# A change to a kernel

A Trainium2 kernel in Tile. Each change is traced through the code before it is run; then its result is given, and at the end why.

## The inputs

The reference program's inputs, by name, type and shape:

~~~text
x: float32 [32, 512, 256]
adj: float32 [512, 512]
L0_gnn_W1: float32 [512, 256]
L0_gnn_b1: float32 [256]
L0_gnn_W2: float32 [256, 1]
L0_gnn_b2: float32 [1]
L0_gnn_Wa: float32 [256, 256]
L0_gnn_ba: float32 [256]
L0_gnn_Wm: float32 [256, 256]
L0_gnn_bm: float32 [256]
L0_gnn_beta1: float32 []
L0_gnn_beta2: float32 []
L0_gnn_beta3: float32 []
L1_gnn_W: float32 [256, 256]
L1_gnn_b: float32 [256]
L2_gnn_W1: float32 [256, 256]
L2_gnn_W2: float32 [256]
L2_gnn_b2: float32 [1]
L2_gnn_bias2: float32 [256]
L3_gnn_W1: float32 [512, 256]
L3_gnn_b1: float32 [256]
L3_gnn_W2: float32 [256, 1]
L3_gnn_b2: float32 [1]
L3_gnn_Wa: float32 [256, 256]
L3_gnn_ba: float32 [256]
L3_gnn_Wm: float32 [256, 256]
L3_gnn_bm: float32 [256]
L3_gnn_beta1: float32 []
L3_gnn_beta2: float32 []
L3_gnn_beta3: float32 []
~~~

## The kernel

This version passes the check below. Lines that stand in the diff are not repeated here, as marked.

~~~python
from contextlib import ExitStack
import concourse.bass as bass
import concourse.tile as tile
from concourse import mybir
# ... lines 5 to 10 stand in the diff
PSUM = bass.MemoryType.PSUM
P = 128
N = 512
D = 256
# ... lines 15 to 127 stand in the diff
            ks = slice(kc * P, (kc + 1) * P)
            pu = psum()
            mm(nc, pu, [(w["W1"][:, c, ks], hT[:, c, :]) for c in range(DC)])
            nc.scalar.activation(puT[:, kc, :], pu, AF.Identity, bias=w["b1"][:, kc, :])
            pv = psum()
            mm(nc, pv, [(w["W1"][:, DC + c, ks], hT[:, c, :]) for c in range(DC)])
            nc.vector.tensor_copy(pvT[:, kc, :], pv)
# ... lines 135 to 146 stand in the diff
                    for j in range(P // G):
                        u = uc * P + j * G + t
                        scalar = puT[:, kc, u : u + 1]
                        if turn % 3 == 2:
                            nc.scalar.activation(hid[:, j, :], pvT[:, kc, :], AF.Relu, bias=scalar)
                        else:
                            nc.vector.tensor_scalar(hid[:, j, :], pvT[:, kc, :], scalar, 0.0, ALU.add, ALU.max)
                        turn += 1
                    for j in range(P // G):
                        nc.tensor.matmul(
                            s[j * G : (j + 1) * G, :],
                            w["slide"][:, kc, G - 1 - t : 2 * G - 1 - t],
                            hid[:, j, :],
                            start=(t == 0 and kc == 0),
# ... lines 161 to 167 stand in the diff
            mm(nc, pa, [(h[:, r, c * P : (c + 1) * P], SA[:, r, :]) for r in range(NC)])
            nc.vector.tensor_copy(aT[:, c, :], pa)
        for vc in range(NC):
            vs = slice(vc * P, (vc + 1) * P)
            pz = psum(D)
            mm(
                nc,
# ... lines 175 to 262 stand in the diff
    + [f"L0_gnn_{n}" for n in _GNN]
    + ["L1_gnn_W", "L1_gnn_b", "L2_gnn_W1", "L2_gnn_W2", "L2_gnn_b2", "L2_gnn_bias2"]
    + [f"L3_gnn_{n}" for n in _GNN]
)
_OUT = ((32, 512, 256), "float32")
def kernel(**inputs):
    import numpy as _np
    import concourse.bacc as _bacc
    import concourse.tile as _tile
    from concourse import mybir as _mybir
    from concourse.bass_utils import run_bass_kernel_spmd as _run
    nc = _bacc.Bacc("TRN2", target_bir_lowering=False, num_devices=1)
    arrays, args = {}, {}
    for name in _INS:
        v = _np.ascontiguousarray(_np.atleast_1d(inputs[name]))
        arrays[f"in_{name}_dram"] = v
        args[name] = nc.dram_tensor(f"in_{name}_dram", v.shape, _mybir.dt.from_np(v.dtype), kind="ExternalInput").ap()
    shape, dtype = _OUT
    out = nc.dram_tensor("out_0_dram", shape, _mybir.dt.from_np(_np.dtype(dtype)), kind="ExternalOutput").ap()
    with _tile.TileContext(nc) as tc:
        adj_seq_kernel(tc, args, out)
    r = _run(nc, [arrays], core_ids=[0])
    return r.results[0]["out_0_dram"]
~~~

## The check

Each version is built for the chip and then run in the instruction-level simulator with its race detector on. The run must end, and the outputs must be finite and agree with the reference within bounds. A version can fail by a data race, a semaphore race, a deadlock, NaN or inf, wrong values, a read of memory that it has not written, or a refusal by the build. The simulator fills memory that was never written with NaN and refuses most reads of bytes that still belong to an earlier tile. Tile gives a tile its slot at its first write; tiles of one tag take their slots in the order in which the code first writes them, while other ready work may be reordered; a deadlock over slots is found when the kernel is built. The race detector takes semaphore waits and drains, with what follows from them, as order. Queue order serves between TensorE's matmuls and transposes, except in the row-tile case below; on another engine it does not order a compute instruction's write after an earlier compute instruction's read, whatever the distance. It also counts as data races, when nothing orders them, two engines on one PSUM bank and 32-partition quadrant, reads included; two matmuls from different row tiles of one tiling mode into one bank and quadrant; and two Pool instructions in which different Q7 cores both read or both write the same 16 partitions, the cores being counted from each operand's start partition. A wait on an engine's compute instruction covers its earlier compute instructions. Most reads of SBUF or PSUM bytes last written under another tensor's name are refused, padding included.

## Change 1, to the kernel above

~~~diff
--- before.py
+++ after.py
@@ -5,6 +5,7 @@
 from concourse.masks import make_identity
 from concourse._compat import with_exitstack
 F32 = mybir.dt.float32
+I32 = mybir.dt.int32
 AF = mybir.ActivationFunctionType
 ALU = mybir.AluOpType
 AX = mybir.AxisListType
@@ -15,113 +16,494 @@
 NC = N // P
 DC = D // P
 G = 32
-PER_ITER = 2
+PER_ITER = 8
+H = P // 2
+def full(uc, vc):
+    return 3 if uc == vc else 2
+def blocks(uc):
+    found, chunks, at = [], [], 0
+    for a in range(0, NC, 2):
+        na, nb = full(uc, a), full(uc, a + 1)
+        found.append((a, at, na * P + H))
+        found.append((a + 1, at + na * P + H, nb * P + H))
+        chunks += [(a, None)] * na + [(a, a + 1)] + [(a + 1, None)] * nb
+        at += (na + nb + 1) * P
+    return found, chunks
+EC = len(blocks(0)[1])
+W = EC * P
 def mm(nc, out, pairs):
     for n, (lhsT, rhs) in enumerate(pairs):
         nc.tensor.matmul(out, lhsT, rhs, start=(n == 0), stop=(n == len(pairs) - 1))
+class Model:
+    def __init__(self, ctx, tc, a):
+        nc = self.nc = tc.nc
+        self.tc, self.a = tc, a
+        const = self.const = ctx.enter_context(tc.tile_pool(name="const", bufs=1))
+        self.ident = const.tile([P, P], F32, name="ident")
+        make_identity(nc, self.ident)
+        self.ones_row = const.tile([1, P], F32, name="ones_row")
+        nc.vector.memset(self.ones_row, 1.0)
+        self.adj = const.tile([P, NC, N], F32, name="adj")
+        for c in range(NC):
+            nc.sync.dma_start(self.adj[:, c, :], a["adj"][c * P : (c + 1) * P, :])
+        with tc.tile_pool(name="temp", bufs=1) as self.temp:
+            self.g0 = self.gnn_weights("L0_gnn")
+            self.g3 = self.gnn_weights("L3_gnn")
+        self.others()
+    def bcast(self, name, n, pool=None):
+        t = (pool or self.const).tile([P, n], F32, name=f"bc_{name}")
+        self.nc.gpsimd.dma_start(t, self.a[name].partition_broadcast(P))
+        return t
+    def load(self, name, shape, view, pool=None):
+        t = (pool or self.const).tile(shape, F32, name=f"w_{name}")
+        self.nc.scalar.dma_start(t, view)
+        return t
+    def column(self, name):
+        t = self.const.tile([P, DC, 1], F32, name=f"col_{name}")
+        self.nc.gpsimd.dma_start(t, self.a[name].rearrange("(c p o) -> p c o", p=P, o=1))
+        return t
+    def gnn_weights(self, L):
+        nc, a, const = self.nc, self.a, self.const
+        w = {"L": L}
+        w["W1"] = self.load(f"{L}_W1", [P, 2 * DC, D], a[f"{L}_W1"].rearrange("(c p) k -> p c k", p=P))
+        w["b1bc"] = self.bcast(f"{L}_b1", D)
+        w["W2bc"] = const.tile([P, D], F32, name=f"{L}_W2bc")
+        nc.gpsimd.dma_start(w["W2bc"], a[f"{L}_W2"].rearrange("k o -> (k o)").partition_broadcast(P))
+        w["b2"] = self.bcast(f"{L}_b2", 1)
+        w["nb2"] = const.tile([P, 1], F32, name=f"{L}_nb2")
+        nc.vector.tensor_scalar(w["nb2"], w["b2"], -1.0, None, ALU.mult)
+        beta = {n: self.bcast(f"{L}_beta{n}", 1) for n in (1, 2, 3)}
+        w["beta1"] = beta[1]
+        w["bcol"] = const.tile([P, DC, 1], F32, name=f"{L}_bcol")
+        w["bbc"] = const.tile([P, D], F32, name=f"{L}_bbc")
+        for key, n, bias in (("Wa", 2, "ba"), ("Wm", 3, "bm")):
+            t = self.load(f"{L}_{key}", [P, DC, D], a[f"{L}_{key}"].rearrange("(c p) e -> p c e", p=P))
+            nc.vector.tensor_scalar(t, t, beta[n], None, ALU.mult)
+            w[key] = t
+            col, bc = self.column(f"{L}_{bias}"), self.bcast(f"{L}_{bias}", D, self.temp)
+            if n == 2:
+                nc.vector.tensor_scalar(w["bcol"], col, beta[n], None, ALU.mult)
+                nc.vector.tensor_scalar(w["bbc"], bc, beta[n], None, ALU.mult)
+            else:
+                nc.vector.scalar_tensor_tensor(w["bcol"], col, beta[n], w["bcol"], ALU.mult, ALU.add)
+                nc.vector.scalar_tensor_tensor(w["bbc"], bc, beta[n], w["bbc"], ALU.mult, ALU.add)
+        return w
+    def others(self):
+        nc, a, const = self.nc, self.a, self.const
+        self.b_1 = self.column("L1_gnn_b")
+        w2 = self.column("L2_gnn_W2")
+        b2 = self.bcast("L2_gnn_b2", 1)
+        self.bias2 = self.column("L2_gnn_bias2")
+        self.twob2 = const.tile([P, 1], F32, name="twob2")
+        nc.vector.tensor_scalar(self.twob2, b2, 2.0, None, ALU.mult)
+        self.WT_1 = const.tile([P, DC, D], F32, name="WT_1")
+        self.WT_2 = const.tile([P, DC, D + 1], F32, name="WT_2")
+        self.q_bc = const.tile([P, DC, P], F32, name="q_bc")
+        self.adjT_dram = self.tc.dram_tile([P, NC, N], F32, name="adjT_dram")
+        with self.tc.tile_pool(name="prep", bufs=2, space=PSUM) as prep, self.tc.tile_pool(name="raw", bufs=1) as raw:
+            adjT = raw.tile([P, NC, N], F32, name="adjT")
+            W1_1 = self.load("L1_gnn_W", [P, DC, D], a["L1_gnn_W"].rearrange("(c p) d -> p c d", p=P), raw)
+            W1_2 = self.load("L2_gnn_W1", [P, DC, D], a["L2_gnn_W1"].rearrange("(c p) i -> p c i", p=P), raw)
+            for c in range(NC):
+                pt = prep.tile([P, N], F32, name="pt")
+                for r in range(NC):
+                    nc.tensor.transpose(pt[:, r * P : (r + 1) * P], self.adj[:, r, c * P : (c + 1) * P], self.ident)
+                nc.vector.tensor_copy(adjT[:, c, :], pt)
+            nc.sync.dma_start(self.adjT_dram, adjT)
+            for src, dst in ((W1_1, self.WT_1), (W1_2, self.WT_2)):
+                for c in range(DC):
+                    pt = prep.tile([P, N], F32, name="pt")
+                    for r in range(DC):
+                        nc.tensor.transpose(pt[:, r * P : (r + 1) * P], src[:, r, c * P : (c + 1) * P], self.ident)
+                    nc.vector.tensor_copy(dst[:, c, 0:D], pt[:, 0:D])
+            for c in range(DC):
+                pq = prep.tile([P, 1], F32, name="pq")
+                mm(nc, pq, [(W1_2[:, r, c * P : (c + 1) * P], w2[:, r, :]) for r in range(DC)])
+                nc.vector.tensor_copy(self.WT_2[:, c, D : D + 1], pq)
+                nc.vector.tensor_copy(self.q_bc[:, c, :], self.WT_2[:, c, D : D + 1].to_broadcast([P, P]))
+class Counts:
+    def __init__(self, m):
+        nc, tc, const = m.nc, m.tc, m.const
+        self.count = const.tile([P, NC, NC], F32, name="count")
+        self.before = const.tile([P, P], F32, name="before")
+        self.excess = const.tile([1, 1], I32, name="excess")
+        nc.gpsimd.memset(self.before, 1.0)
+        nc.gpsimd.affine_select(self.before, self.before, [[1, P]], ALU.is_gt, 0.0, 0, -1)
+        with tc.tile_pool(name="c_sb", bufs=2) as sb, tc.tile_pool(name="c_ps", bufs=1, space=PSUM) as ps:
+            ones_col = sb.tile([P, 1], F32, name="ones_col")
+            nc.vector.memset(ones_col, 1.0)
+            caps = sb.tile([1, NC, NC], F32, name="caps")
+            for uc in range(NC):
+                for vc, _, width in blocks(uc)[0]:
+                    nc.gpsimd.memset(caps[:, uc, vc : vc + 1], float(width))
+            for c in range(NC):
+                mask = sb.tile([P, N], F32, name="mask")
+                nc.vector.tensor_scalar(mask, m.adj[:, c, :], 0.0, None, ALU.not_equal)
+                nc.vector.tensor_reduce(self.count[:, c, :], mask.rearrange("p (c v) -> p c v", c=NC), AX.X, ALU.add)
+            flat = "p a b -> p (a b)"
+            pc = ps.tile([1, NC * NC], F32, name="pc")
+            nc.tensor.matmul(pc, ones_col, self.count.rearrange(flat), start=True, stop=True)
+            over = sb.tile([1, NC * NC], F32, name="over")
+            nc.vector.tensor_tensor(over, pc, caps.rearrange(flat), ALU.subtract)
+            most = sb.tile([1, 1], F32, name="most")
+            nc.vector.tensor_reduce(most, over, AX.X, ALU.max)
+            nc.vector.tensor_copy(self.excess, most)
+class Edges:
+    def __init__(self, ctx, m, counts):
+        nc, tc = m.nc, m.tc
+        const = ctx.enter_context(tc.tile_pool(name="edges", bufs=1))
+        self.GU = const.tile([P, NC, W], F32, name="GU")
+        self.GV = const.tile([P, NC, W], F32, name="GV")
+        self.GUT = const.tile([P, NC, EC, P], F32, name="GUT")
+        self.GVA = const.tile([P, NC, EC, P], F32, name="GVA")
+        before, count = counts.before, counts.count
+        with ExitStack() as sub:
+            one = sub.enter_context(tc.tile_pool(name="e_one", bufs=1))
+            tmp = sub.enter_context(tc.tile_pool(name="e_tmp", bufs=2))
+            ps = sub.enter_context(tc.tile_pool(name="e_ps", bufs=8, space=PSUM))
+            def psum():
+                return ps.tile([P, N], F32, name="e_pst", tag="e_pst")
+            col = one.tile([P, W + 1], F32, name="col")
+            nc.gpsimd.iota(col, [[1, W + 1]], 0, 0, allow_small_or_imprecise_dtypes=True)
+            row = one.tile([P, EC], F32, name="row")
+            nc.gpsimd.iota(row, [[P, EC]], 1, 1, allow_small_or_imprecise_dtypes=True)
+            base = one.tile([1, NC, N], F32, name="base")
+            offset = one.tile([P, NC, NC], F32, name="offset")
+            for uc in range(NC):
+                for vc, at, width in blocks(uc)[0]:
+                    nc.gpsimd.memset(offset[:, uc, vc : vc + 1], float(at))
+                    nc.gpsimd.memset(base[:, uc, vc * P : (vc + 1) * P], float(at + 1))
+            maskT = one.tile([P, NC, N], F32, name="maskT")
+            nc.sync.dma_start(maskT, m.adjT_dram)
+            for c in range(NC):
+                nc.vector.tensor_scalar(maskT[:, c, :], maskT[:, c, :], 0.0, None, ALU.not_equal)
+            first = one.tile([P, NC, NC], F32, name="first")
+            end = one.tile([P, NC, NC], F32, name="end")
+            flat = "p a b -> p (a b)"
+            pf = psum()
+            nc.tensor.matmul(pf[:, 0 : NC * NC], before, count.rearrange(flat), start=True, stop=True)
+            nc.vector.tensor_tensor(first.rearrange(flat), pf[:, 0 : NC * NC], offset.rearrange(flat), ALU.add)
+            nc.vector.tensor_tensor(end, first, count, ALU.add)
+            for uc in range(NC):
+                found, chunks = blocks(uc)
+                slot = tmp.tile([P, N], F32, name="slot")
+                pp = psum()
+                for vc in range(NC):
+                    vs = slice(vc * P, (vc + 1) * P)
+                    pairs = [
+                        (before, count[:, uc, vc : vc + 1].to_broadcast([P, P])),
+                        (m.ones_row, base[:, uc, vs]),
+                        (maskT[:, vc, uc * P : (uc + 1) * P], before),
+                    ]
+                    mm(nc, pp[:, vs], pairs)
+                nc.vector.scalar_tensor_tensor(slot, m.adj[:, uc, :], 0.0, pp, ALU.not_equal, ALU.mult)
+                for vc, at, width in found:
+                    cols = slice(at, at + width)
+                    t = tmp.tile([P, 4 * P], F32, name="from_first")
+                    nc.vector.tensor_scalar(t[:, 0:width], col[:, cols], first[:, uc, vc : vc + 1], None, ALU.is_ge)
+                    nc.vector.scalar_tensor_tensor(
+                        self.GU[:, uc, cols], col[:, cols], end[:, uc, vc : vc + 1], t[:, 0:width], ALU.is_lt, ALU.mult
+                    )
+                    pv = psum()
+                    nc.tensor.matmul(
+                        pv[:, 0:width], slot[:, vc * P : (vc + 1) * P], self.GU[:, uc, cols], start=True, stop=True
+                    )
+                    nc.vector.tensor_tensor(
+                        self.GV[:, uc, cols], pv[:, 0:width], col[:, at + 1 : at + width + 1], ALU.is_equal
+                    )
+                for c0 in range(0, EC, NC):
+                    n = min(NC, EC - c0)
+                    pt, pe, pa = psum(), psum(), psum()
+                    for k in range(n):
+                        c, ks = c0 + k, slice(k * P, (k + 1) * P)
+                        gu = self.GU[:, uc, c * P : (c + 1) * P]
+                        nc.tensor.transpose(pt[:, ks], gu, m.ident)
+                        va, vb = chunks[c]
+                        for out, src in ((pe, slot), (pa, m.adj[:, uc, :])):
+                            if vb is None:
+                                nc.tensor.matmul(out[:, ks], gu, src[:, va * P : (va + 1) * P], start=True, stop=True)
+                            else:
+                                for h, v in ((0, va), (1, vb)):
+                                    nc.tensor.matmul(
+                                        out[h * H : (h + 1) * H, ks],
+                                        gu[:, h * H : (h + 1) * H],
+                                        src[:, v * P : (v + 1) * P],
+                                        start=True,
+                                        stop=True,
+                                    )
+                    nc.scalar.copy(self.GUT[:, uc, c0 : c0 + n, :], pt[:, 0 : n * P].rearrange("p (c u) -> p c u", c=n))
+                    is_at = tmp.tile([P, NC, P], F32, name="is_at")
+                    nc.vector.tensor_tensor(
+                        is_at[:, 0:n, :],
+                        pe[:, 0 : n * P].rearrange("p (c v) -> p c v", c=n),
+                        row[:, c0 : c0 + n].unsqueeze(2).to_broadcast([P, n, P]),
+                        ALU.is_equal,
+                    )
+                    nc.vector.tensor_tensor(
+                        self.GVA[:, uc, c0 : c0 + n, :],
+                        pa[:, 0 : n * P].rearrange("p (c v) -> p c v", c=n),
+                        is_at[:, 0:n, :],
+                        ALU.mult,
+                    )
+class Gnn:
+    def __init__(self, m, e, w, act, small, gat, ps):
+        self.m, self.e, self.w = m, e, w
+        self.act, self.small, self.gat, self.ps = act, small, gat, ps
+    def psum(self):
+        return self.ps.tile([P, N], F32, name="pst", tag="pst")
+    def start(self, h, hT):
+        nc, m, w = self.m.nc, self.m, self.w
+        self.puv = self.act.tile([P, NC, 2 * D], F32, name="puv")
+        self.hWa = self.act.tile([P, NC, D], F32, name="hWa")
+        self.mhT = self.act.tile([P, DC, N], F32, name="mhT")
+        for c in range(NC):
+            cs = slice(c * P, (c + 1) * P)
+            pp = self.psum()
+            mm(nc, pp, [(hT[:, d, cs], w["W1"][:, d :: DC, :]) for d in range(DC)])
+            nc.vector.tensor_tensor(self.puv[:, c, 0:D], pp[:, 0:D], w["b1bc"], ALU.add)
+            nc.scalar.copy(self.puv[:, c, D:], pp[:, D:])
+        for c in range(0, NC, 2):
+            pp = self.psum()
+            for k in range(2):
+                cs = slice((c + k) * P, (c + k + 1) * P)
+                mm(nc, pp[:, k * D : (k + 1) * D], [(hT[:, d, cs], w["Wa"][:, d, :]) for d in range(DC)])
+            nc.scalar.copy(self.hWa[:, c : c + 2, :], pp.rearrange("p (c d) -> p c d", c=2))
+        for c in range(DC):
+            pm = self.psum()
+            mm(nc, pm, [(h[:, r, c * P : (c + 1) * P], m.adj[:, r, :]) for r in range(NC)])
+            nc.vector.tensor_tensor(self.mhT[:, c, :], pm, hT[:, c, :], ALU.mult)
+    def gather(self, uc, s, S):
+        nc, e, w, puv = self.m.nc, self.e, self.w, self.puv
+        _, chunks = blocks(uc)
+        for c0 in range(0, EC, 2):
+            n = min(2, EC - c0)
+            pg = self.gat.tile([P, 2, D], F32, name="pg")
+            for k in range(n):
+                c = c0 + k
+                gu, gv = (g[:, uc, c * P : (c + 1) * P] for g in (e.GU, e.GV))
+                va, vb = chunks[c]
+                ends = [(slice(0, P), va)] if vb is None else [(slice(0, H), va), (slice(H, P), vb)]
+                for r, v in ends:
+                    nc.tensor.matmul(pg[r, k, :], gv[:, r], puv[:, v, D:], start=True, stop=False, skip_group_check=True)
+                nc.tensor.matmul(pg[:, k, :], gu, puv[:, uc, 0:D], start=False, stop=True, skip_group_check=True)
+            for k in range(n):
+                junk = self.small.tile([P, D], F32, name="junk")
+                at = s[:, uc, c0 + k : c0 + k + 1]
+                nc.vector.scalar_tensor_tensor(junk, pg[:, k, :], 0.0, w["W2bc"], ALU.max, ALU.mult, accum_out=at)
+        nc.scalar.activation(S[:, uc, :], s[:, uc, :], AF.Exp, bias=w["nb2"], scale=-1.0)
+        nc.vector.tensor_scalar(S[:, uc, :], S[:, uc, :], 1.0, None, ALU.add)
+        nc.vector.reciprocal(S[:, uc, :], S[:, uc, :])
+    def scatter(self, uc, S, SA):
+        nc, e = self.m.nc, self.e
+        _, chunks = blocks(uc)
+        ge = self.small.tile([P, EC, P], F32, name="ge")
+        nc.gpsimd.tensor_tensor(ge, e.GVA[:, uc, :, :], S[:, uc, :].unsqueeze(2).to_broadcast([P, EC, P]), ALU.mult)
+        sa = self.act.tile([P, NC, P], F32, name="SA", bufs=6)
+        banks = self.psum(), self.psum()
+        for vc in range(NC):
+            parts = [(c, slice(0, P)) for c, vs in enumerate(chunks) if vs == (vc, None)]
+            parts += [(c, slice(0, H)) for c, vs in enumerate(chunks) if vs[1] and vs[0] == vc]
+            parts += [(c, slice(H, P)) for c, vs in enumerate(chunks) if vs[1] == vc]
+            to = banks[vc % 2][:, vc // 2 * P : (vc // 2 + 1) * P]
+            mm(nc, to, [(e.GUT[r, uc, c, :], ge[r, c, :]) for c, r in parts])
+        for b in range(2):
+            nc.scalar.copy(sa[:, b::2, :], banks[b][:, 0 : NC // 2 * P].rearrange("p (c v) -> p c v", v=P))
+        sa = sa.rearrange("p c v -> p (c v)")
+        SA.append(sa)
+    def edges(self):
+        s = self.small.tile([P, NC, EC], F32, name="s")
+        S = self.small.tile([P, NC, EC], F32, name="S")
+        SA = []
+        for uc in range(NC):
+            self.gather(uc, s, S)
+            if uc:
+                self.scatter(uc - 1, S, SA)
+        self.scatter(NC - 1, S, SA)
+        return SA
+def pools(ctx, tc, names):
+    return [ctx.enter_context(tc.tile_pool(name=n, bufs=b, space=s)) if s else ctx.enter_context(tc.tile_pool(name=n, bufs=b)) for n, b, s in names]
+def by_node(t):
+    return t.rearrange("p (c d) -> p c d", c=NC)
 @with_exitstack
-def adj_seq_kernel(ctx: ExitStack, tc: tile.TileContext, a: dict, out: bass.AP):
-    nc = tc.nc
-    x = a["x"]
-    B = x.shape[0]
-    const = ctx.enter_context(tc.tile_pool(name="const", bufs=1))
-    ident = const.tile([P, P], F32, name="ident")
-    make_identity(nc, ident)
-    ones_row = const.tile([1, P], F32, name="ones_row")
-    nc.vector.memset(ones_row, 1.0)
-    adj = const.tile([P, NC, N], F32, name="adj")
-    for c in range(NC):
-        nc.sync.dma_start(adj[:, c, :], a["adj"][c * P : (c + 1) * P, :])
-    adjT = const.tile([P, NC, N], F32, name="adjT")
-    def bcast(name, n):
-        t = const.tile([P, n], F32, name=f"bc_{name}")
-        nc.gpsimd.dma_start(t, a[name].partition_broadcast(P))
-        return t
-    def load(name, shape, view):
-        t = const.tile(shape, F32, name=f"w_{name}")
-        nc.scalar.dma_start(t, view)
-        return t
-    def row(name):
-        t = const.tile([1, D], F32, name=f"row_{name}")
-        nc.gpsimd.dma_start(t, a[name].partition_broadcast(1))
-        return t
-    def prepare_gnn(L):
-        w = {}
-        w["W1"] = load(f"{L}_W1", [P, 2 * DC, D], a[f"{L}_W1"].rearrange("(c p) k -> p c k", p=P))
-        b1 = const.tile([P, DC, 1], F32, name=f"{L}_b1c")
-        nc.gpsimd.dma_start(b1, a[f"{L}_b1"].rearrange("(c p o) -> p c o", p=P, o=1))
-        w["b1"] = b1
-        slide = const.tile([P, DC, 2 * G - 1], F32, name=f"{L}_slide")
+def layer0(ctx, m, e, xr, zs, B):
+    nc, tc, w = m.nc, m.tc, m.g0
+    act, small, gat, ps = pools(ctx, tc, [("act0", 2, None), ("small0", 2, None), ("gat0", 3, PSUM), ("ps0", 5, PSUM)])
+    def one(i):
+        g = Gnn(m, e, w, act, small, gat, ps)
+        h = act.tile([P, NC, D], F32, name="h")
+        nc.sync.dma_start(h, xr[i].rearrange("b p c d -> p (b c) d"))
+        hT = act.tile([P, DC, N], F32, name="hT")
+        for c in range(DC):
+            pt = g.psum()
+            for r in range(NC):
+                nc.tensor.transpose(pt[:, r * P : (r + 1) * P], h[:, r, c * P : (c + 1) * P], m.ident)
+            nc.scalar.copy(hT[:, c, :], pt)
+        g.start(h, hT)
+        SA = g.edges()
+        for c in range(DC):
+            cs = slice(c * P, (c + 1) * P)
+            pz = g.psum()
+            pairs = [(w["Wm"][:, d, cs], g.mhT[:, d, :]) for d in range(DC)]
+            mm(nc, pz, pairs + [(g.hWa[:, r, cs], SA[r]) for r in range(NC)])
+            nc.scalar.activation(hT[:, c, :], hT[:, c, :], AF.Identity, bias=w["bcol"][:, c, :], scale=w["beta1"])
+            nc.vector.tensor_tensor(hT[:, c, :], hT[:, c, :], pz, ALU.add)
+        nc.sync.dma_start(zs[i].rearrange("b p c n -> p (b c) n"), hT)
+    with tc.For_i(0, B, PER_ITER) as i:
+        for k in range(PER_ITER):
+            one(bass.ds(i + k, 1))
+@with_exitstack
+def layers12(ctx, m, zs, x2s, x2Ts, B):
+    nc, tc = m.nc, m.tc
+    act, small, ps = pools(ctx, tc, [("act1", 2, None), ("small1", 2, None), ("ps1", 8, PSUM)])
+    adjT = ctx.enter_context(tc.tile_pool(name="adjT1", bufs=1)).tile([P, NC, N], F32, name="adjT")
+    nc.sync.dma_start(adjT, m.adjT_dram)
+    def psum():
+        return ps.tile([P, N], F32, name="pst", tag="pst")
+    def one(i):
+        zT = act.tile([P, DC, N], F32, name="zT")
+        nc.sync.dma_start(zT, zs[i].rearrange("b p c n -> p (b c) n"))
+        zW = act.tile([P, NC, D], F32, name="zW")
+        for c in range(0, NC, 2):
+            pw = psum()
+            for k in range(2):
+                cs = slice((c + k) * P, (c + k + 1) * P)
+                mm(nc, pw[:, k * D : (k + 1) * D], [(zT[:, d, cs], m.WT_1[:, d, :]) for d in range(DC)])
+            nc.scalar.copy(zW[:, c : c + 2, :], pw.rearrange("p (c d) -> p c d", c=2))
+        yT = act.tile([P, DC, N], F32, name="yT")
+        for c in range(DC):
+            py = psum()
+            mm(nc, py, [(zW[:, r, c * P : (c + 1) * P], adjT[:, r, :]) for r in range(NC)])
+            nc.scalar.activation(yT[:, c, :], py, AF.Relu, bias=m.b_1[:, c, :])
+            nc.vector.tensor_tensor(yT[:, c, :], yT[:, c, :], zT[:, c, :], ALU.add)
+        f1 = small.tile([P, N], F32, name="f1")
+        pf = psum()
+        mm(nc, pf, [(m.q_bc[:, c, :], yT[:, c, :]) for c in range(DC)])
+        nc.scalar.copy(f1, pf)
+        feats = act.tile([P, NC, D], F32, name="feats")
+        fcol = small.tile([P, NC, 1], F32, name="fcol")
+        for c in range(NC):
+            pn = psum()
+            mm(nc, pn[:, 0 : D + 1], [(yT[:, r, c * P : (c + 1) * P], m.WT_2[:, r, :]) for r in range(DC)])
+            nc.scalar.copy(feats[:, c, :], pn[:, 0:D])
+            nc.vector.tensor_scalar(fcol[:, c, :], pn[:, D : D + 1], m.twob2, None, ALU.add)
+        eT = act.tile([P, NC, N], F32, name="eT")
+        for ic in range(NC):
+            t = small.tile([P, N], F32, name="logit")
+            nc.vector.tensor_scalar(t, f1, fcol[:, ic, :], None, ALU.add)
+            nc.vector.scalar_tensor_tensor(t, t, 0.01, t, ALU.mult, ALU.max)
+            mx = small.tile([P, 1], F32, name="mx")
+            nc.vector.tensor_tensor_reduce(t, t, m.adj[:, ic, :], 1.0, -3.0e38, ALU.add, ALU.max, mx)
+            nmx = small.tile([P, 1], F32, name="nmx")
+            nc.vector.tensor_scalar(nmx, mx, -1.0, None, ALU.mult)
+            total = small.tile([P, 1], F32, name="total")
+            ex = small.tile([P, N], F32, name="ex")
+            nc.scalar.activation(ex, t, AF.Exp, bias=nmx, accum_out=total)
+            rs = small.tile([P, 1], F32, name="rs")
+            nc.vector.reciprocal(rs, total)
+            scale = small.tile([P, P], F32, name="scale")
+            nc.vector.tensor_scalar(scale, m.ident, rs, None, ALU.mult)
+            pt = psum()
+            for jc in range(NC):
+                js = slice(jc * P, (jc + 1) * P)
+                nc.tensor.matmul(pt[:, js], ex[:, js], scale, start=True, stop=True)
+            nc.scalar.copy(eT[:, :, ic * P : (ic + 1) * P], pt.rearrange("p (j i) -> p j i", j=NC))
+        x2 = act.tile([P, NC, D], F32, name="x2")
+        for c in range(DC):
+            cs = slice(c * P, (c + 1) * P)
+            pv = psum()
+            mm(nc, pv, [(feats[:, jc, cs], eT[:, jc, :]) for jc in range(NC)])
+            nc.vector.scalar_tensor_tensor(yT[:, c, :], pv, m.bias2[:, c, :], yT[:, c, :], ALU.add, ALU.add)
+        for c in range(0, NC, 2):
+            pt = psum()
+            for k in range(2):
+                for d in range(DC):
+                    at = k * D + d * P
+                    nc.tensor.transpose(pt[:, at : at + P], yT[:, d, (c + k) * P : (c + k + 1) * P], m.ident)
+            nc.scalar.copy(x2[:, c : c + 2, :], pt.rearrange("p (c d) -> p c d", c=2))
+        nc.sync.dma_start(x2Ts[i].rearrange("b p c n -> p (b c) n"), yT)
+        nc.sync.dma_start(x2s[i].rearrange("b p c d -> p (b c) d"), x2)
+    with tc.For_i(0, B, PER_ITER) as i:
+        for k in range(PER_ITER):
+            one(bass.ds(i + k, 1))
+@with_exitstack
+def layer3(ctx, m, e, x2s, x2Ts, outr, B):
+    nc, tc, w = m.nc, m.tc, m.g3
+    act, small, gat, ps = pools(ctx, tc, [("act3", 2, None), ("small3", 2, None), ("gat3", 3, PSUM), ("ps3", 5, PSUM)])
+    def one(i):
+        g = Gnn(m, e, w, act, small, gat, ps)
+        h = act.tile([P, NC, D], F32, name="h")
+        nc.sync.dma_start(h, x2s[i].rearrange("b p c d -> p (b c) d"))
+        hT = act.tile([P, DC, N], F32, name="hT")
+        nc.scalar.dma_start(hT, x2Ts[i].rearrange("b p c n -> p (b c) n"))
+        g.start(h, hT)
+        for c in range(NC):
+            nc.vector.scalar_tensor_tensor(h[:, c, :], h[:, c, :], w["beta1"], w["bbc"], ALU.mult, ALU.add)
+        SA = g.edges()
+        o = act.tile([P, NC, D], F32, name="o")
+        for c in range(0, NC, 2):
+            pz = g.psum()
+            for k in range(2):
+                cs = slice((c + k) * P, (c + k + 1) * P)
+                pairs = [(g.mhT[:, d, cs], w["Wm"][:, d, :]) for d in range(DC)]
+                mm(nc, pz[:, k * D : (k + 1) * D], pairs + [(SA[r][:, cs], g.hWa[:, r, :]) for r in range(NC)])
+            nc.vector.tensor_tensor(o[:, c : c + 2, :], pz.rearrange("p (c d) -> p c d", c=2), h[:, c : c + 2, :], ALU.add)
+        nc.sync.dma_start(outr[i].rearrange("b p c d -> p (b c) d"), o)
+    with tc.For_i(0, B, PER_ITER) as i:
+        for k in range(PER_ITER):
+            one(bass.ds(i + k, 1))
+@with_exitstack
+def sparse_path(ctx, m, counts, xr, outr, B):
+    e = Edges(ctx, m, counts)
+    dram = ctx.enter_context(m.tc.tile_pool(name="dram", bufs=1, space=bass.MemoryType.DRAM))
+    zs = dram.tile([B, P, DC, N], F32, name="zs")
+    x2s = dram.tile([B, P, NC, D], F32, name="x2s")
+    x2Ts = dram.tile([B, P, DC, N], F32, name="x2Ts")
+    layer0(m, e, xr, zs, B)
+    layers12(m, zs, x2s, x2Ts, B)
+    layer3(m, e, x2s, x2Ts, outr, B)
+@with_exitstack
+def dense_path(ctx, m, xr, outr, B):
+    nc, tc, a = m.nc, m.tc, m.a
+    keep = ctx.enter_context(tc.tile_pool(name="keep", bufs=1))
+    act = ctx.enter_context(tc.tile_pool(name="dact", bufs=1))
+    hidp = ctx.enter_context(tc.tile_pool(name="hid", bufs=4))
+    small = ctx.enter_context(tc.tile_pool(name="dsmall", bufs=2))
+    ps_s = ctx.enter_context(tc.tile_pool(name="ps_s", bufs=2, space=PSUM))
+    ps = ctx.enter_context(tc.tile_pool(name="dps", bufs=5, space=PSUM))
+    def psum(n=N):
+        t = ps.tile([P, N], F32, name="dpst", tag="dpst")
+        return t[:, 0:n]
+    adjT = keep.tile([P, NC, N], F32, name="adjT")
+    nc.sync.dma_start(adjT, m.adjT_dram)
+    weights = []
+    for w in (m.g0, m.g3):
+        w = dict(w)
+        L = w["L"]
+        slide = keep.tile([P, DC, 2 * G - 1], F32, name=f"{L}_slide")
         nc.vector.memset(slide, 0.0)
-        w2 = const.tile([P, DC, 1], F32, name=f"{L}_w2")
+        w2 = keep.tile([P, DC, 1], F32, name=f"{L}_w2")
         nc.gpsimd.dma_start(w2, a[f"{L}_W2"].rearrange("(c p) o -> p c o", p=P))
         nc.vector.tensor_copy(slide[:, :, G - 1 : G], w2)
         w["slide"] = slide
-        w["b2"] = bcast(f"{L}_b2", 1)
-        beta = {n: bcast(f"{L}_beta{n}", 1) for n in (1, 2, 3)}
-        w["beta1"] = beta[1]
-        brow = const.tile([1, D], F32, name=f"{L}_brow")
-        for key, n, bias in (("Wa", 2, "ba"), ("Wm", 3, "bm")):
-            t = load(f"{L}_{key}", [P, DC, D], a[f"{L}_{key}"].rearrange("(c p) e -> p c e", p=P))
-            nc.vector.tensor_scalar(t, t, beta[n], None, ALU.mult)
-            w[key] = t
-            r = row(f"{L}_{bias}")
-            if n == 2:
-                nc.vector.tensor_scalar(brow, r, beta[n][0:1, :], None, ALU.mult)
-            else:
-                nc.vector.scalar_tensor_tensor(brow, r, beta[n][0:1, :], brow, ALU.mult, ALU.add)
-        w["brow"] = brow
-        return w
-    g0 = prepare_gnn("L0_gnn")
-    g3 = prepare_gnn("L3_gnn")
-    W1_1 = load("L1_gnn_W", [P, DC, D], a["L1_gnn_W"].rearrange("(c p) d -> p c d", p=P))
-    b_1 = row("L1_gnn_b")
-    W1_2 = load("L2_gnn_W1", [P, DC, D], a["L2_gnn_W1"].rearrange("(c p) i -> p c i", p=P))
-    w2_2 = const.tile([P, DC, 1], F32, name="w2_2")
-    nc.gpsimd.dma_start(w2_2, a["L2_gnn_W2"].rearrange("(c p o) -> p c o", p=P, o=1))
-    b2_2 = bcast("L2_gnn_b2", 1)
-    bias2 = bcast("L2_gnn_bias2", D)
-    twob2 = const.tile([P, 1], F32, name="twob2")
-    nc.vector.tensor_scalar(twob2, b2_2, 2.0, None, ALU.mult)
-    WT_1 = const.tile([P, DC, D], F32, name="WT_1")
-    WT_2 = const.tile([P, DC, D + 1], F32, name="WT_2")
-    q_bc = const.tile([P, DC, P], F32, name="q_bc")
-    with tc.tile_pool(name="prep", bufs=2, space=PSUM) as prep:
-        for c in range(NC):
-            pt = prep.tile([P, N], F32, name="pt")
-            for r in range(NC):
-                nc.tensor.transpose(pt[:, r * P : (r + 1) * P], adj[:, r, c * P : (c + 1) * P], ident)
-            nc.vector.tensor_copy(adjT[:, c, :], pt)
-        for src, dst in ((W1_1, WT_1), (W1_2, WT_2)):
-            for c in range(DC):
-                pt = prep.tile([P, N], F32, name="pt")
-                for r in range(DC):
-                    nc.tensor.transpose(pt[:, r * P : (r + 1) * P], src[:, r, c * P : (c + 1) * P], ident)
-                nc.vector.tensor_copy(dst[:, c, 0:D], pt[:, 0:D])
-        for c in range(DC):
-            pq = prep.tile([P, 1], F32, name="pq")
-            mm(nc, pq, [(W1_2[:, r, c * P : (c + 1) * P], w2_2[:, r, :]) for r in range(DC)])
-            nc.vector.tensor_copy(WT_2[:, c, D : D + 1], pq)
-            nc.vector.tensor_copy(q_bc[:, c, :], WT_2[:, c, D : D + 1].to_broadcast([P, P]))
-    act = ctx.enter_context(tc.tile_pool(name="act", bufs=2))
-    one = ctx.enter_context(tc.tile_pool(name="one", bufs=1))
-    hidp = ctx.enter_context(tc.tile_pool(name="hid", bufs=4))
-    small = ctx.enter_context(tc.tile_pool(name="small", bufs=4))
-    ps_s = ctx.enter_context(tc.tile_pool(name="ps_s", bufs=2, space=PSUM))
-    ps = ctx.enter_context(tc.tile_pool(name="ps", bufs=5, space=PSUM))
-    def psum(n=N):
-        t = ps.tile([P, N], F32, name="pst", tag="pst")
-        return t[:, 0:n]
+        b1 = keep.tile([P, DC, 1], F32, name=f"{L}_b1c")
+        nc.gpsimd.dma_start(b1, a[f"{L}_b1"].rearrange("(c p o) -> p c o", p=P, o=1))
+        w["b1"] = b1
+        weights.append(w)
+    g0, g3 = weights
+    b_1 = keep.tile([1, D], F32, name="row_b_1")
+    nc.gpsimd.dma_start(b_1, a["L1_gnn_b"].partition_broadcast(1))
+    bias2 = keep.tile([P, D], F32, name="bc_bias2")
+    nc.gpsimd.dma_start(bias2, a["L2_gnn_bias2"].partition_broadcast(P))
     def transposed(src, name):
-        t = one.tile([P, DC, N], F32, name=name, tag="srcT", bufs=2)
+        t = act.tile([P, DC, N], F32, name=name, tag="srcT", bufs=2)
         for c in range(DC):
             pt = psum()
             for r in range(NC):
-                nc.tensor.transpose(pt[:, r * P : (r + 1) * P], src[:, r, c * P : (c + 1) * P], ident)
+                nc.tensor.transpose(pt[:, r * P : (r + 1) * P], src[:, r, c * P : (c + 1) * P], m.ident)
             nc.vector.tensor_copy(t[:, c, :], pt)
         return t
     def gnn(h, w, dest):
-        hT = transposed(h, "hT")
+        hT = transposed(h, "dhT")
         puT = act.tile([P, DC, N], F32, name="puT")
         pvT = act.tile([P, DC, N], F32, name="pvT")
         for kc in range(DC):
@@ -135,12 +517,12 @@
         mT = act.tile([P, DC, N], F32, name="mT")
         for c in range(DC):
             pm = psum()
-            mm(nc, pm, [(h[:, r, c * P : (c + 1) * P], adj[:, r, :]) for r in range(NC)])
+            mm(nc, pm, [(h[:, r, c * P : (c + 1) * P], m.adj[:, r, :]) for r in range(NC)])
             nc.vector.tensor_tensor(mT[:, c, :], pm, hT[:, c, :], ALU.mult)
-        SA = act.tile([P, NC, N], F32, name="SA")
+        SA = act.tile([P, NC, N], F32, name="dSA")
         turn = 0
         for uc in range(NC):
-            s = ps_s.tile([P, N], F32, name="s")
+            s = ps_s.tile([P, N], F32, name="ds")
             for t in range(G):
                 for kc in range(DC):
                     hid = hidp.tile([P, P // G, N], F32, name="hid")
@@ -161,7 +543,7 @@
                             stop=(t == G - 1 and kc == DC - 1),
                         )
             nc.scalar.activation(SA[:, uc, :], s, AF.Sigmoid, bias=w["b2"])
-            nc.vector.tensor_tensor(SA[:, uc, :], SA[:, uc, :], adj[:, uc, :], ALU.mult)
+            nc.vector.tensor_tensor(SA[:, uc, :], SA[:, uc, :], m.adj[:, uc, :], ALU.mult)
         aT = act.tile([P, DC, N], F32, name="aT")
         for c in range(DC):
             pa = psum()
@@ -175,88 +557,89 @@
                 pz,
                 [(aT[:, c, vs], w["Wa"][:, c, :]) for c in range(DC)]
                 + [(mT[:, c, vs], w["Wm"][:, c, :]) for c in range(DC)]
-                + [(ones_row, w["brow"])],
+                + [(m.ones_row, w["bbc"][0:1, :])],
             )
             nc.vector.scalar_tensor_tensor(dest(vc), h[:, vc, :], w["beta1"], pz, ALU.mult, ALU.add)
     def layer1(z):
-        msgT = one.tile([P, DC, N], F32, name="msgT")
+        msgT = act.tile([P, DC, N], F32, name="msgT")
         for c in range(DC):
             pm = psum()
             mm(nc, pm, [(z[:, r, c * P : (c + 1) * P], adjT[:, r, :]) for r in range(NC)])
             nc.scalar.copy(msgT[:, c, :], pm)
-        y = one.tile([P, NC, D], F32, name="y")
+        y = act.tile([P, NC, D], F32, name="y")
         for ic in range(NC):
             pr = psum(D)
             mm(
                 nc,
                 pr,
-                [(msgT[:, c, ic * P : (ic + 1) * P], WT_1[:, c, :]) for c in range(DC)] + [(ones_row, b_1)],
+                [(msgT[:, c, ic * P : (ic + 1) * P], m.WT_1[:, c, :]) for c in range(DC)] + [(m.ones_row, b_1)],
             )
             nc.vector.scalar_tensor_tensor(y[:, ic, :], pr, 0.0, z[:, ic, :], ALU.max, ALU.add)
         return y
     def layer2(y):
-        yT = transposed(y, "yT")
-        f1 = one.tile([P, N], F32, name="f1")
+        yT = transposed(y, "dyT")
+        f1 = act.tile([P, N], F32, name="df1")
         pf = psum()
-        mm(nc, pf, [(q_bc[:, c, :], yT[:, c, :]) for c in range(DC)])
+        mm(nc, pf, [(m.q_bc[:, c, :], yT[:, c, :]) for c in range(DC)])
         nc.scalar.copy(f1, pf)
-        feats = one.tile([P, NC, D + 1], F32, name="feats")
-        fcol = one.tile([P, NC, 1], F32, name="fcol")
-        yb = one.tile([P, NC, D], F32, name="yb")
+        feats = act.tile([P, NC, D + 1], F32, name="dfeats")
+        fcol = act.tile([P, NC, 1], F32, name="dfcol")
+        yb = act.tile([P, NC, D], F32, name="dyb")
         nc.gpsimd.memset(feats[:, :, D : D + 1], 1.0)
         for c in range(NC):
             pn = psum(D + 1)
-            mm(nc, pn, [(yT[:, r, c * P : (c + 1) * P], WT_2[:, r, :]) for r in range(DC)])
+            mm(nc, pn, [(yT[:, r, c * P : (c + 1) * P], m.WT_2[:, r, :]) for r in range(DC)])
             nc.scalar.copy(feats[:, c, 0:D], pn[:, 0:D])
-            nc.vector.tensor_scalar(fcol[:, c, :], pn[:, D : D + 1], twob2, None, ALU.add)
+            nc.vector.tensor_scalar(fcol[:, c, :], pn[:, D : D + 1], m.twob2, None, ALU.add)
             nc.gpsimd.tensor_tensor(yb[:, c, :], y[:, c, :], bias2, ALU.add)
-        o = act.tile([P, NC, D], F32, name="x2")
+        o = act.tile([P, NC, D], F32, name="dx2")
         for ic in range(NC):
-            t = small.tile([P, N], F32, name="logit", bufs=2)
+            t = small.tile([P, N], F32, name="dlogit")
             nc.vector.tensor_scalar(t, f1, fcol[:, ic, :], None, ALU.add)
-            l = small.tile([P, N], F32, name="leaky", bufs=2)
+            l = small.tile([P, N], F32, name="dleaky")
             nc.vector.scalar_tensor_tensor(l, t, 0.01, t, ALU.mult, ALU.max)
-            nc.vector.tensor_tensor(l, l, adj[:, ic, :], ALU.add)
-            mx = small.tile([P, 1], F32, name="mx")
+            nc.vector.tensor_tensor(l, l, m.adj[:, ic, :], ALU.add)
+            mx = small.tile([P, 1], F32, name="dmx")
             nc.vector.tensor_reduce(mx, l, AX.X, ALU.max)
-            nmx = small.tile([P, 1], F32, name="nmx")
+            nmx = small.tile([P, 1], F32, name="dnmx")
             nc.vector.tensor_scalar(nmx, mx, -1.0, None, ALU.mult)
-            e = small.tile([P, N], F32, name="e", bufs=2)
-            nc.scalar.activation(e, l, AF.Exp, bias=nmx)
+            ex = small.tile([P, N], F32, name="dex")
+            nc.scalar.activation(ex, l, AF.Exp, bias=nmx)
             pt = psum()
             for jc in range(NC):
                 js = slice(jc * P, (jc + 1) * P)
-                nc.tensor.transpose(pt[:, js], e[:, js], ident)
-            eT = small.tile([P, N], F32, name="eT", bufs=2)
+                nc.tensor.transpose(pt[:, js], ex[:, js], m.ident)
+            eT = small.tile([P, N], F32, name="deT")
             nc.scalar.copy(eT, pt)
             pv = psum(D + 1)
             mm(nc, pv, [(eT[:, jc * P : (jc + 1) * P], feats[:, jc, :]) for jc in range(NC)])
-            rs = small.tile([P, 1], F32, name="rs")
+            rs = small.tile([P, 1], F32, name="drs")
             nc.vector.reciprocal(rs, pv[:, D : D + 1])
             nc.vector.scalar_tensor_tensor(o[:, ic, :], pv[:, 0:D], rs, yb[:, ic, :], ALU.mult, ALU.add)
         return o
-    xr = x.rearrange("b (c p) d -> b c p d", p=P)
-    outr = out.rearrange("b (c p) d -> b c p d", p=P)
-    with tc.For_i(0, B, PER_ITER) as i:
-        hs = []
-        for k in range(PER_ITER):
-            h = act.tile([P, NC, D], F32, name="h")
-            for c in range(NC):
-                src = xr[bass.ds(i + k, 1), c].rearrange("b p d -> p (b d)")
-                (nc.sync if c % 2 == 0 else nc.scalar).dma_start(h[:, c, :], src)
-            hs.append(h)
-        zs = []
-        for h in hs:
-            z = act.tile([P, NC, D], F32, name="z")
-            gnn(h, g0, lambda vc, z=z: z[:, vc, :])
-            zs.append(z)
-        x2s = [layer2(layer1(z)) for z in zs]
-        for k, x2 in enumerate(x2s):
-            o = act.tile([P, NC, D], F32, name="o")
-            gnn(x2, g3, lambda vc, o=o: o[:, vc, :])
-            for c in range(NC):
-                dst = outr[bass.ds(i + k, 1), c].rearrange("b p d -> p (b d)")
-                nc.sync.dma_start(dst, o[:, c, :])
+    with tc.For_i(0, B, 1) as i:
+        h = act.tile([P, NC, D], F32, name="dh")
+        nc.sync.dma_start(h, xr[bass.ds(i, 1)].rearrange("b p c d -> p (b c) d"))
+        z = act.tile([P, NC, D], F32, name="dz")
+        gnn(h, g0, lambda vc: z[:, vc, :])
+        x2 = layer2(layer1(z))
+        o = act.tile([P, NC, D], F32, name="do")
+        gnn(x2, g3, lambda vc: o[:, vc, :])
+        nc.sync.dma_start(outr[bass.ds(i, 1)].rearrange("b p c d -> p (b c) d"), o)
+@with_exitstack
+def adj_seq_kernel(ctx: ExitStack, tc: tile.TileContext, a: dict, out: bass.AP):
+    nc = tc.nc
+    x = a["x"]
+    B = x.shape[0]
+    xr = x.rearrange("b (c p) d -> b p c d", p=P)
+    outr = out.rearrange("b (c p) d -> b p c d", p=P)
+    m = Model(ctx, tc, a)
+    counts = Counts(m)
+    excess = nc.values_load(counts.excess[0:1, 0:1])
+    with tc.If(excess > 0) as branch:
+        dense_path(m, xr, outr, B)
+    with branch.Else():
+        sparse_path(m, counts, xr, outr, B)
 _GNN = ["W1", "b1", "W2", "b2", "Wa", "ba", "Wm", "bm", "beta1", "beta2", "beta3"]
 _INS = (
     ["x", "adj"]
~~~

### Trace

1. Hunks in order.
- Hunk 1 adds `I32`.
- Hunk 2 sets `PER_ITER = 8` and adds `H`, `blocks`, `EC`, `W`. It adds `Model` (pools const, temp, prep, raw, DRAM `adjT_dram`), `Counts`, `Edges` (GU, GV, GUT, GVA, PSUM `e_ps` 8), `Gnn` (gat 3 banks, ps 5), `layer0`, `layers12`, `layer3`, `sparse_path`, and the head of `dense_path`.
- Hunks 3 and 4 rename to `m.adj`, `dSA`, `ds`.
- Hunk 5 uses `w["bbc"][0:1, :]`, moves tiles to `act` (bufs 1), and adds the top level with `values_load` and `tc.If`.

2. `blocks(0)`: a=0 gives na=3, nb=2, found (0,0,448), (1,448,320), 6 chunks, at=768. a=2 gives na=nb=2, found (2,768,320), (3,1088,320), 5 chunks. EC=11, W=1408. For uc=2 the pairs swap, also 11. The widest block, 448, fits `from_first` [P,512] and one bank. The slice `col[:, at+1 : at+width+1]` ends at 1409 = W+1, in bounds.

3. SBUF per partition, in bytes.
- const: ident 512, ones_row 512, adj 8192.
- Per GNN: W1 4096, b1bc, W2bc and bbc 3072, Wa and Wm 4096, about eight small tiles at about 32 each, roughly 11.5K. Two make 23K.
- WT_1 2048, WT_2 2080, q_bc 1024, before 512, small tiles under 0.3K. const totals about 38 KiB.
- edges: four tiles of 4·1408·4 = 22528, 88 KiB. Resident total is 126 KiB.
- `Edges` scratch: col 5.5K, base 8K, maskT 8K, tmp 3·2·2K = 12K, about 34K. Fits.
- layer0 act, bufs 2: h, hT, hWa, mhT at 4K and puv at 8K give 48K. SA 6·2K = 12K. small: junk 2K, ge 11K, s and S under 1K. About 74K, total 200 KiB.
- layer3 adds `o` at 2·4K = 8K, total about 208 KiB. The Trainium skill, SBUF — State Buffer, gives about 208 KiB usable, so this total is added in bytes.

4. Layer3 in bytes, tiles rounded to 32.
- Base const: 512+512+8192 = 9216.
- Per GNN: 4096+3072+4096 = 11264, plus b2, nb2, three betas, bcol and two columns, 8·32 = 256, giving 11520. Two give 23040.
- others: b_1, w2, b2, bias2, twob2 160, plus 2048+2080+1024, giving 5312.
- Counts: 64+512+32 = 608. const = 38176.
- edges = 90112.
- act3: 2·(4096·5+8192) = 57344, plus SA 12288, giving 69632.
- small3: 2048+11264+2·2·192 = 14080.
- Total 212000 against about 212,800, so about 800 bytes are spare. The exact limit is not printed. On this figure it fits.
- layers12: act 2·(5·4K+8K) = 56K, small about 14K, adjT 8K, total 204 KiB = 208.9 kB. It fits.

5. PSUM counts. prep has two tags at 2 bufs, 4 banks. `e_ps` has 8, with pt, pe, pa live together. `layer0` and `layer3` hold 3+5, and `layers12` holds 8. `pg` is 2·256·4 = 2048 bytes, one bank. `scatter` holds two `pst` at once out of 5. Dense holds 2+5. No total exceeds 8.

6. Slot cycles. Four `SA` tiles live per item, bufs 6. `first`/`end`, `s`/`S` and the `bc_*` names are distinct tags. In `temp` the four broadcast names differ. `hT` and `h` at bufs 2 release by the end of each `one`. In dense, `dh`, `dz`, `dx2`, `do` have separate tags and `srcT` has 2 slots. No tile waits on its own successor.

7. Written bits in `gather`. For c0=0, k=0: gv matmul with start=True over all partitions, then gu accumulates and closes. k=1 starts afterwards in the same bank, so only bits of a finished group clear. For mixed chunk c=3 (k=1 of c0=2): `pg[0:64,1,:]` start clears quadrants 0-1, and `pg[64:128,1,:]` start clears quadrants 2-3. The gu matmul then adds on set bits everywhere. These are column tiles with K=128, so no row tiles are involved. The last trip c0=10 has n=1 and reads only k=0. `s[:, uc, 0:11]` is fully written before the Exp.

8. `Edges` accumulation. In `pp[:, vs]`, the second pair `(m.ones_row, base[:, uc, vs])` has K=1 at partition 0, row tile 0 only, one such matmul per group. All of them use the same row tile. The mixed-chunk writes `out[h*H:(h+1)*H, ks]` are column tiles. `base` and `offset` are fully set, since `found` covers every vc. The values work as follows. slot = prefix + at + 1 + rank within row. GV compares with col+1. `row` = 1 + 128c + p. Empty slots give 0, which never equals col+1.

9. Do two row tiles write one bank in `scatter`? `parts` for vc=0, uc=0: chunks 0,1,2 full, then `(3, slice(0,H))`. For vc=1: chunks 4,5 full, then `(3, slice(H,P))`. The operands `e.GUT[r, uc, c, :]` and `ge[r, c, :]` then have K=64, at row tile 0 or row tile 64. `to = banks[vc % 2][...]` sends vc=0 and vc=2 (both rows 0:64) to bank 0, and vc=1 and vc=3 (both rows 64:128) to bank 1. Within one bank the K=64 matmuls share one row tile. The full K=128 matmuls belong to another tiling mode. The two `psum()` tiles are live together, so their banks differ. The `vc % 2` line closes it.

10. Two engines on one bank. `pp` in `start` is read by VectorE (0:D) and ScalarE (D:), and `pn` in `layers12` by ScalarE (0:D) and VectorE (D:D+1). Both are one tile, and Tile serializes same-bank pairs of two engines within a tensor. Every VectorE op takes at most one PSUM tensor input, for example `over`, `slot`, GV, `is_at`, GVA, `junk`, `o`. GpSimd operands `ge`, GVA and `S` are all SBUF and start at partition 0.

11. DRAM names. `adjT_dram` is written in `others` before either branch reads it. `zs`, `x2s` and `x2Ts` are written for all 32 items in four trips of 8 before the next loop reads them. The load `h <- xr[i]` moves runs of 256 contiguous floats.

12. NaN or inf. `Exp(-s - b2)` could overflow for a very negative s. Ordinary scores stay far from -88. Empty slots give s = relu(0)·W2 = 0, and GVA zeroes them. The softmax subtracts `mx`, so `total` ≥ 1. `tensor_tensor_reduce(t, t, adj, 1.0, -3.0e38, add, max, mx)` writes the sum and the maximum if its argument order is as written. The Trainium skill does not say what that order is.

13. New operand forms. These are `w["W1"][:, d :: DC, :]` as a [128,2,256] moving operand, a broadcast rhs of `count`, the fp32 `iota`, `dram_tile`, `values_load`, and pools and loops opened inside `tc.If`. The printed lines show no illegal shape. The builder's acceptance of these forms is not printed. For d=0 the W1 slice picks chunks 0 and 2, the u and v halves, matching the old indices `c` and `DC + c`.

14. Weighing. No printed line gives a fault that is certain. The riskiest access is the pair of K=64 matmuls in `scatter`, closed by `banks[vc % 2]`. Next comes the layer3 SBUF total, about 800 bytes under the limit. A refusal at build, over space or over one of the forms in step 13, is the likeliest failure. The forecast is a pass, held with moderate confidence.

Verdict before the run: it passes the check (chance of passing: 57 in 100).

### Result

The version passed the check. It also gave the right result on a Trainium2 chip.

## Why change 1 passed

A near version failed with a data race:

~~~text
PsumBankConflict: PSUM bank conflict (core 0): PE WRITE(pst_5997) and the earlier PE WRITE(pst_5997) both use PSUM bank 3, partitions 0-31, and nothing orders them: the earlier instruction is PE instruction #326 and engine PE is only synchronized with PE instructions through #311. PSUM collision: two Tensor Engine matmuls from different row tiles (stationary operands at SBUF partitions 0 and 64, tiling mode 64x128) write the same PSUM bank quadrant (partitions 0-127 and 0-127) without ordering. The PE array runs different row tiles of one tiling mode concurrently; on trn2 this is NRT error 1004 (PSUM_COLLISION) at 4 or more fp32 columns per matmul and silently wrong sums at 1-2 columns.
[cut]
~~~

From that version to this one:

~~~diff
--- before.py
+++ after.py
@@ -299,12 +299,15 @@
         ge = self.small.tile([P, EC, P], F32, name="ge")
         nc.gpsimd.tensor_tensor(ge, e.GVA[:, uc, :, :], S[:, uc, :].unsqueeze(2).to_broadcast([P, EC, P]), ALU.mult)
-        pa = self.psum()
+        sa = self.act.tile([P, NC, P], F32, name="SA", bufs=6)
+        banks = self.psum(), self.psum()
         for vc in range(NC):
             parts = [(c, slice(0, P)) for c, vs in enumerate(chunks) if vs == (vc, None)]
             parts += [(c, slice(0, H)) for c, vs in enumerate(chunks) if vs[1] and vs[0] == vc]
             parts += [(c, slice(H, P)) for c, vs in enumerate(chunks) if vs[1] == vc]
-            mm(nc, pa[:, vc * P : (vc + 1) * P], [(e.GUT[r, uc, c, :], ge[r, c, :]) for c, r in parts])
-        sa = self.act.tile([P, N], F32, name="SA", bufs=6)
-        nc.scalar.copy(sa, pa)
+            to = banks[vc % 2][:, vc // 2 * P : (vc // 2 + 1) * P]
+            mm(nc, to, [(e.GUT[r, uc, c, :], ge[r, c, :]) for c, r in parts])
+        for b in range(2):
+            nc.scalar.copy(sa[:, b::2, :], banks[b][:, 0 : NC // 2 * P].rearrange("p (c v) -> p c v", v=P))
+        sa = sa.rearrange("p c v -> p (c v)")
         SA.append(sa)
     def edges(self):
~~~

The weakest place is `scatter`. A mixed chunk gives its first 64 edge slots to one `vc` and its last 64 to the next. So `parts` ends in a K=64 matmul on `slice(0, H)` for vc=0 and vc=2, and on `slice(H, P)` for vc=1 and vc=3. These are two row tiles of one tiling mode.

The near version sent all four groups into one tile, `pa = self.psum()`, at `pa[:, vc * P : (vc + 1) * P]`. Its message names that case: two PE writes to one `pst` tile in bank 3, with stationary operands at SBUF partitions 0 and 64 in mode 64x128, and nothing ordering them. The half-chunk matmuls of `scatter` are the only K=64 matmuls in the printed code, so the two instructions are two of them, one on each half. Disjoint columns did not help.

The message and the Trainium skill, PSUM — Partial Sum Buffer, state the same rule: different row tiles of one tiling mode must not write one bank and quadrant at once, and software has to keep them apart.

This version takes `banks = self.psum(), self.psum()` and writes `banks[vc % 2]`. Among the K=64 matmuls, even `vc` uses only row tile 0 and odd `vc` only row tile 64, so within one `scatter` call each bank sees one K=64 row tile. The half writes in `gather` and `Edges` keep K=128 and split only the output partitions.

The trace in hindsight. Step 9 decided it: it traced the K=64 matmuls to `banks[vc % 2]`, the line the near version lacked.

Step 4 is right in its layer3 sums; its layers12 "total 204 KiB" adds rounded terms and comes out about 1.4 KiB high. The stated terms are const 38176, edges 90112, act 57344 and adjT 8192; small holds f1, logit and ex at 2·2048 each, scale 1024 and five small tags 320, which is 13632. The total is 207456 bytes, about 202.6 KiB, against the trace's 208.9 kB; the step's conclusion that it fits holds.

Steps 4, 12 and 13 rested on an unprinted limit, argument order and builder acceptance. The pass settles that the build accepts the space and the operand forms. The agreement with the reference settles the argument order, since the near version's race in `scatter` shows that the run takes the sparse path.

To carry over. When a change splits the contraction of a matmul into partition halves (0:64 and 64:128), list which PSUM tile each half writes, and check that, even at disjoint columns, the two halves never write the same bank and quadrant in one tiling mode with nothing ordering them.
